# A change to a kernel

A Trainium2 kernel in raw Bass for eight cores. Each change is traced through the code before it is run; then its result is given, and at the end why.

## The inputs

From the reference program:

~~~python
kernel_name = 'mk_hybrid_d1_jaxref_r8_91c56b'
~~~

The reference program's inputs, by name, type and shape, before any split over the cores:

~~~text
L0_attn_a_x: float32 [16, 256, 128]
L0_attn_a_W_attn: float32 [128, 384]
L0_attn_a_W_proj: float32 [128, 128]
L0_attn_b_W_in: float32 [128, 512]
L0_attn_b_conv_w: float32 [4, 1, 256]
L0_attn_b_conv_b: float32 [256]
L0_attn_b_W_x: float32 [256, 96]
L0_attn_b_W_dt: float32 [64, 256]
L0_attn_b_b_dt: float32 [256]
L0_attn_b_A_log: float32 [256, 16]
L0_attn_b_D: float32 [256]
L0_attn_b_W_out: float32 [256, 128]
L0_ffn_w_freq_real: float32 [128, 128]
L0_ffn_w_freq_imag: float32 [128, 128]
L0_ffn_bias: float32 [128]
~~~

## The kernel

This version passes the check below. Parts that the changes do not touch are left out, as marked.

~~~python
from contextlib import ExitStack
import numpy as np
import concourse.bass as bass
from concourse import mybir
F32 = mybir.dt.float32
BF16 = mybir.dt.bfloat16
ALU = mybir.AluOpType
ACT = mybir.ActivationFunctionType
AX = mybir.AxisListType
NCORES = 8
P = 128
B, T, C = 16 // NCORES, 256, 128
TT = T // P
NH, HS, NL = 16, 8, 64
NP = NH // 2
# ... lines 16 to 18 left out
ZC = NL + HS
VC = 2 * HS
DI, DT = 256, 2
NS, RK, KC = 16, 64, 4
NQ = 2
NU = NS // NQ
PARTS = 3
NBC = 2 * PARTS * NS
# ... lines 27 to 29 left out
SPARE = B - 1
POOL_UNITS = (range(NU), range(NU - 1))
WIDE = 7
EPS = 1e-5
# ... lines 34 to 85 left out
TAB, TABW = table_layout(("ident", P), ("eps", 1), ("one", 1), ("qmask", HH), ("kmask", HH),
                         ("part1", 1), ("part2", 1), ("pick", 2 * NS), ("halfsum", P))
DFT, DFTW = table_layout(("cos", C), ("sin", C), ("nsin", C), ("icos", C), ("insin", C))
def shape_tables():
# ... lines 90 to 100 left out
    put("eps", EPS)
    put("one", 1.0)
    r = np.arange(P)[:, None]
    put("part1", -((r % (PARTS * NS) // NS >= 1) & (r < NBC)).astype(np.float32))
    put("part2", -((r % (PARTS * NS) // NS >= 2) & (r < NBC)).astype(np.float32))
    n = np.arange(2 * NS)[None, :]
    put("pick", (r < NBC) & (r // (PARTS * NS) == n // NS) & (r % NS == n % NS))
    angle = 2 * np.pi * (np.outer(p, p) % C) / C
# ... lines 109 to 111 left out
    put_dft("icos", -0.5 * np.cos(angle) / C)
    put_dft("insin", 0.5 * np.sin(angle) / C)
    return tab, dft
def steps_of(engine):
    for word in ORDER[engine].split():
        step, b = word.split("/")
        step, _, n = step.partition(".")
        yield step, int(b), int(n or 0)
class Link:
    def __init__(self, sem):
        self.sem, self.n = sem, 0
    def __call__(self, eng, ins):
        self.n += 1
        ins.then_inc(self.sem, 1)
        eng.wait_ge(self.sem, self.n)
def hybrid_layer_kernel(nc, x, W_attn, W_proj, W_in, conv_w, conv_b, W_x, W_dt, b_dt, A_log, D, W_out,
                        w_re, w_im, bias, tab, dft, out):
    ctx = ExitStack()
    with ctx:
        def sb(name, shape, dt=F32):
            return ctx.enter_context(nc.sbuf_tensor(name, shape, dt))
        def each(name, shape, dt=F32):
            return [sb(f"{name}_{b}", shape, dt) for b in range(B)]
        tb = sb("tb", [P, TABW])
        df = sb("df", [P, DFTW])
        pick_s = sb("pick_s", [P, 2, NS, P], BF16)
        wqkv = sb("wqkv", [P, 3 * C])
        wproj = sb("wproj", [P, C])
        turned = sb("turned", [P, 1 + DT, P])
        wprojT, woutT = turned[:, 0, :], turned[:, 1:1 + DT, :]
        win = sb("win", [P, 2 * DI])
        convw_b = sb("convw_b", [P, KC, P])
        wconv = sb("wconv", [P, KC, P])
        taps = sb("taps", [P, KC])
        convb, nconvb = sb("convb", [P, DT]), sb("nconvb", [P, DT])
        wx = sb("wx", [P, DT, RK + 2 * NS])
        wxT = sb("wxT", [RK, DT, P])
        wbc = sb("wbc", [P, DT, 2, PARTS, NS])
        wdt = sb("wdt", [RK, DI])
        wxdt = sb("wxdt", [P, DT, DI])
        bdt = sb("bdt", [P, DT])
        negA = sb("negA", [P, DT, NS])
        dskip = sb("dskip", [P, DT])
        ddiag = sb("ddiag", [P, DT, P])
        wout = sb("wout", [P, DT, C])
        wre = sb("wre", [P, P])
        wim = sb("wim", [P, P])
        fT = sb("fT", [P, 2, P])
        ffnM = sb("ffnM", [P, C])
        foldedM = sb("foldedM", [P, 1 + DT, C])
        projM, outM = foldedM[:, 0, :], foldedM[:, 1:1 + DT, :]
        bias_b = sb("bias_b", [P, C])
        idle = sb("idle", [P, 512], BF16)
        def const(name):
            return tb[:, TAB[name][0]:TAB[name][1]]
        def wave(name):
            return df[:, DFT[name][0]:DFT[name][1]]
        ident = const("ident")
        SC = DT * NQ * T
        arena = each("arena", [P, 8 * SC])
# ... lines 172 to 175 left out
        EN = [a.rearrange("p (q t) -> p q t", t=T) for a in part(NP * T)]
        ENT = [a.rearrange("p (q t m) -> p q t m", q=NP, t=TT) for a in part(NP * T)]
        ELT = [a.rearrange("p (t q m) -> p t q m", q=NP, t=TT) for a in part(NP * T)]
# ... lines 179 to 184 left out
        work = each("work", [P, 4 * NP * ZC])
        Kw, Yz, Sz, Gz = ([a[:, n * NP * ZC:(n + 1) * NP * ZC].rearrange("p (q c) -> p q c", c=ZC) for a in work]
# ... lines 187 to 189 left out
        xin = sb("xin", [P, B, TT, C])
        xT = each("xT", [P, T])
        a_xn = each("a_xn", [P, TT, C])
        a_xT = each("a_xT", [P, T])
        xpool = each("xpool", [P, NL])
        qkT = each("qkT", [P, 2, T])
        v1 = each("v1", [P, TT, NH, VC])
        wT = each("wT", [P, 2, P])
        qz = each("qz", [P, HH, NL])
        kz = each("kz", [P, HH, NL])
        klu = each("klu", [P, NL])
        nmaxK, sumK, rsumK = each("nmaxK", [P, NP]), each("sumK", [P, NP]), each("rsumK", [P, NP])
        nmaxN, rsumN = each("nmaxN", [P, NP]), each("rsumN", [P, NP])
        den, rden = each("den", [P, NP]), each("rden", [P, NP])
        nmaxL = each("nmaxL", [P, NH])
        zp = each("zp", [P, NP, 2, VC])
# ... lines 206 to 213 stand in the diff
        u, sres = each("u", [P, DT, T]), each("sres", [P, DT, T])
        spe, delta, du = each("spe", [P, DT, T]), each("delta", [P, DT, T]), each("du", [P, DT, T])
        bcf = each("bcf", [NBC, T])
        bch = each("bch", [NBC, T], BF16)
# ... lines 218 to 227 stand in the diff
        def bank(b, k):
            return PS[:, 4 * b + k, :]
        def pairs(b):
            return banks(b, 2, 2).rearrange("p e (q m) -> p (e q) m", m=P)
        def first_column(j):
            return NL if j == NITER - 1 else 0
        def sem(name):
            return ctx.enter_context(nc.semaphore(name))
        once = """xT_ps xT_ready a_xn_ready a_xT_ps a_xT_ready xpool_ready lm_ps qz_ready klu_ready kz_ready
            k_ps k_ready q_ps q_ready v_ps v_ready K_ps K_sub K_exp K_ready cs_ps den_ready nv_ps w_ready Y0_ps
            wT_ps wT_ready zp_ready Ls_ps y_ps yT_ready proj_ps f_ps x1_ready x1b_ready x2_ready
            m_xn_ready m_xT_ps m_xT_ready x2T_ps x2T_ready v1_ps conv1_ready conv_ps ve_ready ve_cut vgate_ready u_ready
            res_ps re_ready re_cut rgate_ready sres_ready dt_ps spe_ready spe_cut sp_ready delta_ready
            bc_ps bc_hi bc_ready dA_zero ym_ready out_ps g_ps x3_ready x3b_ready x4_ready""".split()
        S = {n: sem(n) for n in once}
        var_ready = [sem(f"var_ready{n}") for n in range(4)]
        rs_ready = [sem(f"rs_ready{n}") for n in range(4)]
# ... lines 245 to 252 stand in the diff
        heads_go = sem("heads_go")
        block = ctx.enter_context(nc.Block())
        @block.sync
        def _(sp):
            sp.dma_start(xin[:, :, :, :], x.rearrange("b (t p) c -> p b t c", p=P)).then_inc(I["x_in"], 16)
            sp.dma_start(tb[:, :], tab).then_inc(I["tab_in"], 16)
            sp.dma_start(wqkv[:, :], W_attn).then_inc(I["qkv_in"], 16)
            for dst, src in ((df[:, :], dft), (wre[:, :], w_re), (wim[:, :], w_im), (wproj[:, :], W_proj),
                             (wout[:, :, :], W_out.rearrange("(t p) c -> p t c", p=P)),
                             (bias_b[:, :], bias.rearrange("(a c) -> a c", a=1).broadcast_to([P, C]))):
                sp.dma_start(dst, src).then_inc(I["ffn_in"], 16)
            for dst, src in ((wx[:, :, :], W_x.rearrange("(t p) r -> p t r", p=P)), (wdt[:, :], W_dt),
                             (win[:, :], W_in),
                             (convw_b[:, :, :], conv_w[:, :, 0:P].rearrange("k a d -> a k d").broadcast_to([P, KC, P])),
                             (negA[:, :, :], A_log.rearrange("(t p) n -> p t n", p=P))):
                sp.dma_start(dst, src).then_inc(I["mamba_in"], 16)
            sp.dma_start(taps[:, :], conv_w[:, :, P:DI].rearrange("k a p -> p (k a)"),
                         allow_slow_non_contiguous=True).then_inc(I["mamba_in"], 16)
            for dst, src in ((convb, conv_b), (bdt, b_dt), (dskip, D)):
                sp.dma_start(dst[:, :], src.rearrange("(t p) -> p t", p=P),
                             allow_slow_non_contiguous=True).then_inc(I["mamba_in"], 16)
            for b in range(B):
                sp.wait_ge(S["x4_ready"], b + 1)
                sp.dma_start(out[b].rearrange("(t p) c -> p t c", p=P), x4[b][:, :, :]).then_inc(I["x_out"], 16)
            sp.wait_ge(I["x_out"], 16 * B)
        @block.tensor
        def _(pe):
            def turn(dst, src, done):
                for t in range(TT):
                    mm = pe.transpose(dst[:, t * P:(t + 1) * P], src[:, t, :], ident)
                mm.then_inc(done, 1)
            def project(dst, *terms):
                for t in range(TT):
                    for n, (xT, w) in enumerate(terms):
                        mm = pe.matmul(dst[:, t * C:(t + 1) * C], xT[:, t * P:(t + 1) * P], w,
                                       start=(n == 0), stop=(n == len(terms) - 1))
                return mm
            def keep_busy(dst, n):
                for _ in range(n):
                    pe.matmul(dst[:, :], idle[:, 0:P], idle[:, :], start=True, stop=True)
            def turn_x(b, _):
                turn(bank(b, 3), xin[:, b], S["xT_ps"])
            def turn_xn(b, _):
# ... lines 296 to 298 left out
                for k in range(2):
                    for t in range(TT):
                        mm = pe.transpose(bank(b, k)[:, t * P:(t + 1) * P], a_xn[b][:, t, :], ident)
                mm.then_inc(S["a_xT_ps"], 1)
            def landmarks(b):
                pe.wait_ge(I["qkv_in"], 16)
                pe.wait_ge(S["xpool_ready"], b + 1)
                pe.wait_ge(S["xT_ready"], b + 1)
                for n in range(2):
                    mm = pe.matmul(bank(b, 2 + n)[:, 0:NL], wqkv[:, n * C:(n + 1) * C], xpool[b][:, :],
                                   start=True, stop=True)
                mm.then_inc(S["lm_ps"], 1)
            def k_rows(b):
                pe.wait_ge(S["a_xT_ready"], b + 1)
                pe.matmul(bank(b, 0)[:, 0:T], wqkv[:, C:2 * C], a_xT[b][:, :], start=True, stop=True
                          ).then_inc(S["k_ps"], 1)
            def q_rows(b):
                pe.matmul(bank(b, 1)[:, 0:T], wqkv[:, 0:C], a_xT[b][:, :], start=True, stop=True
                          ).then_inc(S["q_ps"], 1)
            def v_rows(b, _):
                pe.wait_ge(S["k_ready"], b + 1)
                project(bank(b, 0), (a_xT[b], wqkv[:, 2 * C:3 * C])).then_inc(S["v_ps"], 1)
# ... lines 321 to 346 left out
            def turn_N(b, j):
                pe.wait_ge(E["N_exp"][b], j + 1)
                for s in range(2):
                    for i in range(2):
                        for t in range(TT):
# ... lines 352 to 354 left out
            def column_sums(b, _):
                pe.wait_ge(S["K_ready"], b + 1)
                pe.wait_ge(E["NT_out"][b], 1)
                pe.matmul(bank(b, 0), const("halfsum"), Kw[b][:, :, 0:NL], start=True, stop=True
                          ).then_inc(S["cs_ps"], 1)
            def N_values(b, _):
                pe.wait_ge(E["NT_out"][b], 2)
                pe.wait_ge(E["NT_out_v"][b], 2)
                for g in range(2):
                    for t in range(TT):
                        for c in range(4):
                            q = 4 * g + c
                            mm = pe.matmul(bank(b, 1)[32 * c:32 * c + 32, g * P:(g + 1) * P],
                                           v1[b][:, t, 2 * q:2 * q + 2, :], ENT[b][:, q, t, :],
                                           start=(t == 0), stop=(t == TT - 1))
# ... lines 370 to 375 left out
            def by_head(b, lhs, rhs, c0, done):
                order = [(s, 4 * s + p) for p in range(4) for s in range(2)]
                order += [(1 - s, 4 * s + p) for p in range(4) for s in range(2)]
                pe.sem_inc(heads_go, 1)
                for s, q in order:
                    h = slice(s * NL, (s + 1) * NL)
                    mm = pe.matmul(pairs(b)[h, q, c0:ZC], lhs[b][h, q, 0:NL], rhs[b][h, q, c0:ZC],
                                   start=True, stop=True)
                mm.then_inc(done, 1)
            def first_Y(b, _):
                keep_busy(bank(b, 2), IDLE["Y0"][b])
                pe.wait_ge(S["w_ready"], b + 1)
                by_head(b, Kw, Kw, 0, S["Y0_ps"])
            def square(b, j):
                pe.wait_ge(E["Y_ready"][b], j + 1)
                keep_busy(bank(b, 2), IDLE["square"][NITER * b + j])
                by_head(b, Yz, Yz, 0, E["sq_ps"][b])
# ... lines 393 to 399 stand in the diff
                    pe.wait_ge(S["den_ready"], b + 1)
                    pe.wait_ge(S["w_ready"], b + 1)
                    if b == SPARE:
                        pe.wait_ge(I["projM_sb"], 1)
                        pe.wait_ge(I["dt_sb"], 1)
                else:
                    pe.wait_ge(E["LT_out"][b], t)
                pe.sem_inc(heads_go, 1)
                for s in range(2):
# ... lines 409 to 422 left out
            def L_sums(b, _):
                pe.wait_ge(E["LT_out"][b], TT)
# ... lines 425 to 436 left out
            def turn_m(b, _):
                keep_busy(bank(b, 0), IDLE["norm"][b])
                pe.wait_ge(S["m_xn_ready"], b + 1)
                turn(bank(b, 0), m_xn[b], S["m_xT_ps"])
            def conv(b, _):
# ... lines 442 to 444 left out
                if b == 0:
                    pe.wait_ge(I["wconv_ready"], 1)
# ... lines 447 to 459 left out
            def turn_x2(b, _):
                pe.wait_ge(S["x2_ready"], b + 1)
                turn(bank(b, 1), x2[b], S["x2T_ps"])
# ... lines 463 to 478 left out
            def pick(b, k, s):
                for n in range(NQ):
                    mm = pe.matmul(bank(b, 1)[:, n * T:(n + 1) * T], pick_s[:, s, NQ * k + n, :], bcs[b][:, :],
                                   start=True, stop=True)
                return mm
            def pick_b(b, k):
# ... lines 485 to 489 left out
                pick(b, k, 0).then_inc(E["b_ps"][b], 1)
            def pick_c(b, k):
                pe.wait_ge(E["dBu_ready"][b], k + 1)
                pick(b, k, 1).then_inc(E["c_ps"][b], 1)
# ... lines 494 to 516 left out
            def turn_weights(b, _):
                pe.wait_ge(I["ffn_in"], 16 * NFFN)
                pe.wait_ge(I["mamba_in"], 16 * NMAMBA)
# ... lines 520 to 523 left out
                    pe.transpose(bank(SPARE, 1)[:, (1 + d) * P:(2 + d) * P], wout[:, d, :], ident)
                for d in range(DT):
                    pe.transpose(bank(SPARE, 0)[0:RK, (2 + d) * P:(3 + d) * P], wx[:, d, 0:RK], ident)
                re, im = bank(SPARE, 0)[:, 0:P], bank(SPARE, 0)[:, P:2 * P]
                pe.matmul(re, wre[:, :], wave("cos"), start=True, stop=False)
                pe.matmul(re, wim[:, :], wave("sin"), start=False, stop=True)
                pe.matmul(im, wim[:, :], wave("cos"), start=True, stop=False)
                pe.matmul(im, wre[:, :], wave("nsin"), start=False, stop=True).then_inc(I["turned_ps"], 1)
            def fold_back(b, _):
# ... lines 533 to 543 stand in the diff
                for d in range(DT):
                    mm = pe.matmul(bank(SPARE, 0)[:, (1 + d) * P:(2 + d) * P], woutT[:, d, :], ffnM[:, :],
                                   start=True, stop=True)
                mm.then_inc(I["projM_ps"], 1)
            def landmarks_k_q(b, _):
                landmarks(b)
                k_rows(b)
                q_rows(b)
            pe.wait_ge(I["idle_ready"], 1)
            keep_busy(bank(1, 2), IDLE["x"][0])
            pe.wait_ge(I["tab_in"], 16)
            pe.wait_ge(I["x_in"], 16)
# ... lines 556 to 558 left out
                     first_ffn, "norm": turn_m, "conv": conv, "res": residual, "x2T": turn_x2, "delta": delta_rows, "bc":
                     bc_rows, "b": pick_b, "c": pick_c, "sum": sum_states, "out": project_out, "g": second_ffn,
                     "turn_weights": turn_weights, "fold_back": fold_back, "fold_projections": fold_projections}
            for step, b, n in steps_of("PE"):
                steps[step](b, n)
        @block.scalar
        def _(act):
            act.preload_act_table_set("natural_log_exp_and_others")
            def copy(dst, src, scale=1.0):
# ... lines 568 to 583 stand in the diff
            def a_xT_out(b, _):
                act.wait_ge(S["a_xT_ps"], b + 1)
                copy(a_xT[b][:, :], bank(b, 0)[:, 0:T], scale=-0.5).then_inc(S["a_xT_ready"], 1)
            def klu_out(b):
                act.wait_ge(S["lm_ps"], b + 1)
                copy(klu[b][:, :], bank(b, 3)[:, 0:NL], scale=-0.5 / POOLED).then_inc(S["klu_ready"], 1)
            def k_out(b):
                act.wait_ge(S["k_ps"], b + 1)
                copy(qkT[b][:, 1, :], bank(b, 0)[:, 0:T]).then_inc(S["k_ready"], 1)
            def q_out(b, _):
                act.wait_ge(S["q_ps"], b + 1)
                copy(qkT[b][:, 0, :], bank(b, 1)[:, 0:T]).then_inc(S["q_ready"], 1)
# ... lines 596 to 602 stand in the diff
                act.wait_ge(S["K_sub"], b + 1)
                act.activation(Kw[b][:, :, 0:NL], Kw[b][:, :, 0:NL], ACT.Exp).then_inc(S["K_exp"], 1)
            def N_exp(b, j):
                act.wait_ge(E["N_max"][b], j + 1)
                for n in range(4):
                    s, i = n // 2, n % 2
                    ins = act.activation(EN[b][:, 4 * s + 2 * j + i, :], bank(b, 2 * j + s)[:, i * T:(i + 1) * T],
                                         ACT.Exp, bias=nmaxN[b][:, 4 * j + n:4 * j + n + 1])
                ins.then_inc(E["N_exp"][b], 1)
            def NT_out(b, j):
                act.wait_ge(E["NT_ps"][b], j + 1)
                copy(ENT[b][:, 2 * j:2 * j + 2, :, :], bank(b, 2 * j).rearrange("p (i t m) -> p i t m", i=2, t=TT)
                     ).then_inc(E["NT_out"][b], 1)
            def Y_in_G(b, j):
                act.wait_ge(E["Y_ready"][b], j + 1)
                c0 = first_column(j)
                copy(Gz[b][:, :, c0:ZC], Yz[b][:, :, c0:ZC], scale=Y_IN_G).then_inc(E["Yc_ready"][b], 1)
            def L_exp(b, t):
# ... lines 621 to 623 left out
                act.activation(EL[b], EL[b], ACT.Exp).then_inc(E["L_exp"][b], 1)
            def LT_out(b, t):
                act.wait_ge(E["LT_ps"][b], t + 1)
                copy(ELT[b][:, t, :, :].rearrange("p (e q) m -> p e (q m)", e=2), banks(b, 0, 2)
                     ).then_inc(E["LT_out"][b], 1)
            def wT_out(b, _):
                act.wait_ge(S["wT_ps"], b + 1)
                copy(wT[b][:, :, :], bank(b, 1)[:, 0:T].rearrange("p (g m) -> p g m", g=2)).then_inc(S["wT_ready"], 1)
            def m_xT_out(b, _):
                act.wait_ge(S["m_xT_ps"], b + 1)
                copy(xpT[b][:, KC - 1:], bank(b, 0)[:, 0:T], scale=-0.5).then_inc(S["m_xT_ready"], 1)
            def x2T_out(b, _):
                act.wait_ge(S["x2T_ps"], b + 1)
                copy(x2T[b][:, :], bank(b, 1)[:, 0:T]).then_inc(S["x2T_ready"], 1)
            def gate(g, cut, done, b):
                act.wait_ge(S[cut], b + 1)
                act_link(act, act.activation(g[b][:, :, :], g[b][:, :, :], ACT.Ln, bias=const("one")))
                act.activation(g[b][:, :, :], g[b][:, :, :], ACT.Exp, scale=-1.0).then_inc(S[done], 1)
# ... lines 642 to 645 left out
            def v_exp(b, _):
                act.wait_ge(S["conv_ps"], b + 1)
                act.activation(vgate[b][:, 0, :], bank(b, 2)[:, 0:T], ACT.Exp, scale=-1.0, bias=nconvb[:, 0:1])
                act.wait_ge(S["conv1_ready"], b + 1)
                act.activation(vgate[b][:, 1, :], conv1[b][:, :], ACT.Exp, scale=-1.0).then_inc(S["ve_ready"], 1)
            def res_exp(b, _):
                act.wait_ge(S["res_ps"], b + 1)
                act.activation(rgate[b][:, :, :], bank(b, 3).rearrange("p (d t) -> p d t", t=T), ACT.Exp, scale=-1.0
                               ).then_inc(S["re_ready"], 1)
            def sp_exp(b, _):
                act.wait_ge(S["dt_ps"], b + 1)
                for d in range(DT):
                    ins = act.activation(spe[b][:, d, :], bank(b, 0)[:, d * T:(d + 1) * T], ACT.Exp,
                                         bias=bdt[:, d:d + 1])
                ins.then_inc(S["spe_ready"], 1)
            def sp_log(b, _):
                act.wait_ge(S["spe_cut"], b + 1)
                act.activation(spe[b][:, :, :], spe[b][:, :, :], ACT.Ln, bias=const("one")).then_inc(S["sp_ready"], 1)
            def bc_out(b, _):
                act.wait_ge(S["bc_ps"], b + 1)
                copy(bch[b][:, :], bank(b, 1)[0:NBC, 0:T]).then_inc(S["bc_hi"], 1)
            def decay(b, k):
# ... lines 668 to 671 left out
                for d in range(DT):
                    for n in range(NQ):
                        ins = act.activation(dA[b][:, k % 2, d, n, 1:T], delta[b][:, d, 1:T], ACT.Exp,
                                             scale=negA[:, d, NQ * k + n:NQ * k + n + 1])
                ins.then_inc(E["dA_ready"][b], 1)
            def c_out(b, k):
                act.wait_ge(E["c_ps"][b], k + 1)
                if k >= 2:
                    act.wait_ge(E["hc_ready"][b], k - 1)
# ... lines 681 to 691 stand in the diff
                copy(wxT[:, :, :], bank(SPARE, 0)[0:RK, 2 * P:4 * P].rearrange("p (d c) -> p d c", d=DT))
                copy(turned[:, :, :], bank(SPARE, 1)[:, 0:3 * P].rearrange("p (n c) -> p n c", n=3)
                     ).then_inc(I["turned_sb"], 1)
# ... lines 695 to 703 stand in the diff
                copy(foldedM[:, :, :], bank(SPARE, 0)[:, 0:3 * P].rearrange("p (n c) -> p n c", n=3)
                     ).then_inc(I["projM_sb"], 1)
            def landmarks_k(b, _):
                klu_out(b)
                k_out(b)
            act.wait_ge(I["tab_in"], 16)
            steps = {"x": x_out_of_psum, "rstd0": rstd_0, "xn": a_xT_out, "landmarks": landmarks_k, "q": q_out, "v":
                     v_out, "K_exp": K_exp, "N": N_exp, "NT": NT_out, "Yc": Y_in_G, "L_sub": L_exp, "LT":
                     LT_out, "w": wT_out, "proj": rstd_1, "stats": rstd_2, "norm": m_xT_out, "conv": v_exp, "v_gate":
                     v_gate, "res": res_exp, "x2T": x2T_out, "res_gate": res_gate, "delta": sp_exp, "bc": bc_out, "soft":
                     sp_log, "decay": decay, "c": c_out, "out": rstd_3, "turn_weights": turned_out, "fold_back":
                     folded_out, "fold_projections": projections_out}
            for step, b, n in steps_of("ACT"):
# ... lines 717 to 740 stand in the diff
                                   win[:, 0:P].unsqueeze(1).broadcast_to([P, KC, P]), ALU.mult)
                for d in range(DT):
                    for s in range(2):
                        pool.tensor_copy(wbc[:, d, s, :, :], wx[:, d, RK + s * NS:RK + (s + 1) * NS].unsqueeze(1)
                                         .broadcast_to([P, PARTS, NS]))
                pool.tensor_tensor(ddiag[:, :, :], ident.unsqueeze(1).broadcast_to([P, DT, P]),
                                   spread(dskip[:, :], P), ALU.mult).then_inc(I["wconv_ready"], 1)
            def landmark_keys(b, _):
                pool.wait_ge(S["klu_ready"], b + 1)
                pool.tensor_tensor(kz[b][:, :, :], klu[b][:, :].unsqueeze(1).broadcast_to([P, HH, NL]),
                                   spread(const("kmask"), NL), ALU.mult).then_inc(S["kz_ready"], 1)
            def Y_less_S(b, j):
                pool.wait_ge(E["Yc_ready"][b], j + 1)
                pool.wait_ge(E["S_ready"][b], j + 1)
                c0 = first_column(j)
                pool.tensor_tensor(Gz[b][:, :, c0:ZC], Gz[b][:, :, c0:ZC], Sz[b][:, :, c0:ZC], ALU.subtract
                                   ).then_inc(E["G_ready"][b], 1)
            def biased(b, dst, src, ready, done):
                pool.wait_ge(I["ffn_in"], 16 * NFFN)
                pool.wait_ge(S[ready], b + 1)
                pool.tensor_tensor(dst[b][:, :, :], src[b][:, :, :], bias_b[:, :].unsqueeze(1).broadcast_to([P, TT, C]),
                                   ALU.add).then_inc(S[done], 1)
# ... lines 763 to 766 left out
            def times_c(b, k):
# ... lines 768 to 771 left out
                pool.tensor_tensor(hc[b][:, k % 2].rearrange("p d n t -> p d (n t)"),
                                   hst[b][:, k % 2].rearrange("p d n t -> p d (n t)"),
                                   c_sb[b][:, k % 2].rearrange("p n t -> p (n t)").unsqueeze(1)
                                   .broadcast_to([P, DT, NQ * T]), ALU.mult).then_inc(E["hc_ready"][b], 1)
            def biased_1(b, _):
                biased(b, x1b, x1, "x1_ready", "x1b_ready")
            def biased_3(b, _):
                biased(b, x3b, x3, "x3_ready", "x3b_ready")
            pool.wait_ge(I["tab_in"], 16)
# ... lines 781 to 783 left out
                steps[step](b, n)
        @block.vector
        def _(dve):
            def spread(ap, n):
                return ap.unsqueeze(2).broadcast_to([ap.shape[0], ap.shape[1], n])
            def statistics(tiles, s, m, done):
                for t, rows in enumerate(tiles):
                    ins = dve.bn_stats(s[:, t, :], rows)
                dve_link(dve, ins)
# ... lines 793 to 810 stand in the diff
                dve.wait_ge(S["a_xT_ps"], b + 1)
                dve.tensor_reduce(xpool[b][:, :], bank(b, 1)[:, 0:T].rearrange("p (l r) -> p l r", r=POOLED),
                                  AX.X, ALU.add).then_inc(S["xpool_ready"], 1)
            def landmark_queries(b, _):
                dve.wait_ge(S["lm_ps"], b + 1)
                dve.tensor_tensor(qz[b][:, :, :], bank(b, 2)[:, 0:NL].unsqueeze(1).broadcast_to([P, HH, NL]),
                                  spread(const("qmask"), NL), ALU.mult).then_inc(S["qz_ready"], 1)
            def K_less_max(b, _):
                dve.wait_ge(S["K_ps"], b + 1)
                sc = banks(b, 2, 2)[:, :, 0:4 * NL].rearrange("p s (i m) -> p s i m", m=NL)
                mx = nmaxK[b][:, :].rearrange("p (s i) -> p s i", s=2)
                dve_link(dve, dve.tensor_reduce(mx, sc, AX.X, ALU.max, negate=True))
                dve.tensor_tensor(Kw[b][:, :, 0:NL].rearrange("p (s i) m -> p s i m", s=2), sc,
                                  mx.unsqueeze(3).broadcast_to([P, 2, 4, NL]), ALU.add).then_inc(S["K_sub"], 1)
# ... lines 825 to 829 left out
            def NT_out(b, j):
                dve.wait_ge(E["NT_ps"][b], j + 1)
                dve.tensor_copy(ENT[b][:, 4 + 2 * j:6 + 2 * j, :, :],
                                bank(b, 2 * j + 1).rearrange("p (i t m) -> p i t m", i=2, t=TT)
                                ).then_inc(E["NT_out_v"][b], 1)
            def K_softmax(b, _):
                dve.wait_ge(S["K_exp"], b + 1)
                dve_link(dve, dve.tensor_reduce(sumK[b][:, :], Kw[b][:, :, 0:NL], AX.X, ALU.add))
                dve_link(dve, dve.reciprocal(rsumK[b][:, :], sumK[b][:, :]))
                dve.tensor_tensor(Kw[b][:, :, 0:NL], Kw[b][:, :, 0:NL], spread(rsumK[b][:, :], NL), ALU.mult
                                  ).then_inc(S["K_ready"], 1)
            def denominators(b, _):
                dve.wait_ge(S["cs_ps"], b + 1)
                dve_link(dve, dve.tensor_reduce(den[b][:, :], bank(b, 0).rearrange("p (q m) -> p q m", m=NL),
                                                AX.X, ALU.max))
                dve.reciprocal(rden[b][:, :], den[b][:, :]).then_inc(S["den_ready"], 1)
            def N_rows(b, _):
                dve.wait_ge(S["nv_ps"], b + 1)
                nv = bank(b, 1)[:, T:T + NP * 2 * VC].rearrange("p (q c) -> p q c", c=2 * VC)
                for s in range(2):
                    h = slice(s * NL, (s + 1) * NL)
                    ins = dve.reciprocal(rsumN[b][h, :], nv[h, :, s * VC + HS])
                dve_link(dve, ins)
                for s in range(2):
                    h = slice(s * NL, (s + 1) * NL)
                    ins = dve.tensor_tensor(Kw[b][h, :, NL:ZC], nv[h, :, s * VC:s * VC + HS],
                                            spread(rsumN[b][h, :], HS), ALU.mult)
                ins.then_inc(S["w_ready"], 1)
            def first_Y(b, _):
                dve.wait_ge(S["Y0_ps"], b + 1)
                dve.tensor_tensor(Yz[b][:, :, :], pairs(b)[:, :, 0:ZC], spread(rden[b][:, :], ZC), ALU.mult
                                  ).then_inc(E["Y_ready"][b], 1)
            def S_of_square(b, j):
                dve.wait_ge(E["sq_ps"][b], j + 1)
                dve.scalar_tensor_tensor(out=Sz[b][:, :, :], in0=Yz[b][:, :, :], scalar=Y_IN_S,
                                         in1=pairs(b)[:, :, 0:ZC], op0=ALU.mult, op1=ALU.add
                                         ).then_inc(E["S_ready"][b], 1)
            def next_Y(b, j):
                dve.wait_ge(E["cube_ps"][b], j + 1)
                dve.wait_ge(E["G_ready"][b], j + 1)
                if j < NITER - 1:
                    dve.scalar_tensor_tensor(out=Yz[b][:, :, :], in0=pairs(b)[:, :, 0:ZC], scalar=SS_IN_Y,
                                             in1=Gz[b][:, :, :], op0=ALU.mult, op1=ALU.add
                                             ).then_inc(E["Y_ready"][b], 1)
                else:
                    for s in range(2):
                        h = slice(s * NL, (s + 1) * NL)
                        ins = dve.scalar_tensor_tensor(out=zp[b][h, :, 0, s * HS:(s + 1) * HS],
                                                       in0=pairs(b)[h, :, NL:ZC], scalar=SS_IN_Y,
                                                       in1=Gz[b][h, :, NL:ZC], op0=ALU.mult, op1=ALU.add)
                    ins.then_inc(S["zp_ready"], 1)
# ... lines 881 to 885 left out
            def L_less_max(b, t):
# ... lines 887 to 889 left out
                dve.tensor_tensor(EL[b], L_flat(b), spread(nmaxL[b][:, :], NL), ALU.add).then_inc(E["L_sub"][b], 1)
            def L_rows(b, _):
                dve.wait_ge(S["Ls_ps"], b + 1)
                dve_link(dve, dve.reciprocal(rsumL[b][:, :], bank(b, 0)[:, 0:T]))
            def attended(b, _):
                dve.wait_ge(S["y_ps"], b + 1)
                dve.tensor_tensor(yT[b][:, :], bank(b, 1)[:, 0:T], rsumL[b][:, :], ALU.mult).then_inc(S["yT_ready"], 1)
            def add_rows(b, dst, src, k, ready, done):
                dve.wait_ge(S[ready], b + 1)
                dve.tensor_tensor(dst[b][:, :, :], src, bank(b, k)[:, 0:T].rearrange("p (t c) -> p t c", c=C), ALU.add
# ... lines 900 to 911 stand in the diff
                add_rows(b, x1, xin[:, b], 2, "proj_ps", "x1_ready")
                stats_of(1, b, x1)
            def first_ffn(b, _):
                ffn(1, b, x2, x1b, 3, ("f_ps", "x1b_ready"), "x2_ready")
            def mamba_stats(b, _):
# ... lines 917 to 923 stand in the diff
                dve.tensor_scalar(g[b][:, :, :], g[b][:, :, :], LN_MOST, None, ALU.min).then_inc(S[done], 1)
            def convolve(b, _):
                dve.wait_ge(I["mamba_in"], 16 * NMAMBA)
                dve.wait_ge(S["v1_ps"], b + 1)
                dve_link(dve, dve.tensor_scalar(conv1[b][:, :], bank(b, 0)[:, 0:T], taps[:, 0:1], convb[:, 1:2],
                                                ALU.mult, ALU.add))
                for k in range(1, KC):
                    ins = dve.scalar_tensor_tensor(out=conv1[b][:, :], in0=bank(b, 0)[:, k:k + T],
                                                   scalar=taps[:, k:k + 1], in1=conv1[b][:, :],
                                                   op0=ALU.mult, op1=ALU.add)
                    if k < KC - 1:
                        dve_link(dve, ins)
                ins.then_inc(S["conv1_ready"], 1)
# ... lines 937 to 940 left out
            def silu_v(b, _):
                dve.wait_ge(S["vgate_ready"], b + 1)
                dve.scalar_tensor_tensor(out=u[b][:, 0, :], in0=bank(b, 2)[:, 0:T], scalar=convb[:, 0:1],
                                         in1=vgate[b][:, 0, :], op0=ALU.add, op1=ALU.mult)
                dve.tensor_tensor(u[b][:, 1, :], conv1[b][:, :], vgate[b][:, 1, :], ALU.mult).then_inc(S["u_ready"], 1)
            def silu_res(b, _):
                dve.wait_ge(S["rgate_ready"], b + 1)
                dve.tensor_tensor(sres[b][:, :, :], bank(b, 3).rearrange("p (d t) -> p d t", t=T), rgate[b][:, :, :],
                                  ALU.mult).then_inc(S["sres_ready"], 1)
            def cut_delta(b, _):
                cut(b, spe, "spe_ready", "spe_cut")
            def split_bc(b, _):
                dve.wait_ge(S["bc_hi"], b + 1)
                dve_link(dve, dve.scalar_tensor_tensor(out=bcf[b][:, :], in0=bch[b][:, :],
                                                       scalar=const("part1")[0:NBC, :], in1=bank(b, 1)[0:NBC, 0:T],
                                                       op0=ALU.mult, op1=ALU.add))
                dve_link(dve, dve.tensor_copy(bch[b][:, :], bcf[b][:, :]))
                dve.scalar_tensor_tensor(out=bcs[b][0:NBC, :], in0=bch[b][:, :], scalar=const("part2")[0:NBC, :],
                                         in1=bcf[b][:, :], op0=ALU.mult, op1=ALU.add).then_inc(S["bc_ready"], 1)
            def softplus(b, _):
                dve.wait_ge(S["sp_ready"], b + 1)
                for d in range(DT):
                    ins = dve.scalar_tensor_tensor(out=delta[b][:, d, :], in0=bank(b, 0)[:, d * T:(d + 1) * T],
                                                   scalar=bdt[:, d:d + 1], in1=spe[b][:, d, :],
                                                   op0=ALU.add, op1=ALU.max)
                ins.then_inc(S["delta_ready"], 1)
                dve.wait_ge(S["delta_ready"], b + 1)
                dve_link(dve, dve.tensor_tensor(du[b][:, :, :], delta[b][:, :, :], u[b][:, :, :], ALU.mult))
            def driven(b):
                return banks(b, 2, 2).rearrange("p d (n t) -> p d n t", t=T)
            def drive(b, k):
# ... lines 972 to 976 left out
                dve.tensor_tensor(driven(b), bank(b, 1).rearrange("p (n t) -> p n t", t=T).unsqueeze(1)
                                  .broadcast_to([P, DT, NQ, T]),
                                  du[b][:, :, :].unsqueeze(2).broadcast_to([P, DT, NQ, T]), ALU.mult
                                  ).then_inc(E["dBu_ready"][b], 1)
            def scan(b, k):
# ... lines 982 to 989 left out
                dve.tensor_tensor_scan(flat(hst[b][:, k % 2]), flat(dA[b][:, k % 2]), flat(driven(b)), 0.0,
                                       ALU.mult, ALU.add
                                       ).then_inc(E["h_ready"][b], 1)
            def last_times_c(b, k):
# ... lines 994 to 996 left out
                dve.tensor_tensor(hc[b][:, k % 2].rearrange("p d n t -> p d (n t)"),
                                  hst[b][:, k % 2].rearrange("p d n t -> p d (n t)"),
                                  bank(b, 1).unsqueeze(1).broadcast_to([P, DT, NQ * T]), ALU.mult
                                  ).then_inc(E["last_hc"][b], 1)
            def gated(b, _):
                dve.wait_ge(E["sum_ps"][b], NU)
                dve.wait_ge(S["sres_ready"], b + 1)
                dve.tensor_tensor(ym[b][:, :, :], bank(b, 0).rearrange("p (d t) -> p d t", t=T), sres[b][:, :, :],
                                  ALU.mult).then_inc(S["ym_ready"], 1)
            def second_ffn_stats(b, _):
                add_rows(b, x3, x2[b][:, :, :], 1, "out_ps", "x3_ready")
                stats_of(3, b, x3)
            def second_ffn(b, _):
                ffn(3, b, x4, x3b, 2, ("g_ps", "x3b_ready"), "x4_ready")
            def first_norm(b, _):
                normalise(a_xn[b], xin[:, b], mv0, rs0, b * TT, S["a_xn_ready"])
# ... lines 1013 to 1019 stand in the diff
                     "cube": next_Y, "L": L_max, "L_sub": L_less_max, "L_sums": L_rows, "L_values": attended, "proj": first_ffn_stats, "ffn1": first_ffn, "stats": mamba_stats, "norm": mamba_norm,
                     "conv": convolve, "cut_v": cut_v, "u": silu_v, "cut_res": cut_res, "sres": silu_res, "delta":
                     cut_delta, "bc": split_bc, "soft": softplus, "drive": drive, "scan": scan, "hc": last_times_c,
                     "gated": gated, "out": second_ffn_stats, "ffn2": second_ffn}
            for step, b, n in steps_of("DVE"):
                steps[step](b, n)
_INS = ['L0_attn_a_x', 'L0_attn_a_W_attn', 'L0_attn_a_W_proj', 'L0_attn_b_W_in', 'L0_attn_b_conv_w',
        'L0_attn_b_conv_b', 'L0_attn_b_W_x', 'L0_attn_b_W_dt', 'L0_attn_b_b_dt', 'L0_attn_b_A_log',
        'L0_attn_b_D', 'L0_attn_b_W_out', 'L0_ffn_w_freq_real', 'L0_ffn_w_freq_imag', 'L0_ffn_bias']
def kernel(**inputs):
# ... lines 1030 to 1038 left out
    for name, a in arrays.items():
        shards = _np.split(a, NCORES) if name == "L0_attn_a_x" else [a] * NCORES
        for core, shard in zip(cores, shards):
            core[f"in_{name}"] = shard
        args.append(nc.dram_tensor(f"in_{name}", shards[0].shape, _mybir.dt.from_np(a.dtype), kind="ExternalInput").ap())
    args.append(nc.dram_tensor("out_x", (B, T, C), F32, kind="ExternalOutput").ap())
# ... lines 1045 to 1047 left out
~~~

## The check

Each version is built for the chip and then run in the instruction-level simulator with its race detector on. The run must end, and the outputs must be finite and agree with the reference within bounds. A version can fail by a data race, a semaphore race, a deadlock, NaN or inf, wrong values, a read of memory that it has not written, or a refusal by the build. The simulator fills memory that was never written with NaN and refuses most reads of bytes that still belong to an earlier tile.

## Change 1, to the kernel above

~~~diff
--- before.py
+++ after.py
@@ -206,8 +206,8 @@
         heads_one = sb("heads_one", [P, 3, VC])
         rsumL = each("rsumL", [P, T])
         yT = each("yT", [P, T])
-        x1, x1b, x2, x3, x3b, x4 = (each(n, [P, TT, C]) for n in ("x1", "x1b", "x2", "x3", "x3b", "x4"))
-        m_xn = each("m_xn", [P, TT, C])
+        x1, x1b, x2, m_xn = (each(n, [P, TT, C]) for n in ("x1", "x1b", "x2", "m_xn"))
+        x3, x3b, x4 = x1, x1b, m_xn
         x2T = each("x2T", [P, T])
         xpT = each("xpT", [P, KC - 1 + T])
         conv1 = each("conv1", [P, T])
@@ -218,10 +218,13 @@
         bcs = each("bcs", [P, T], BF16)
         c_sb = each("c_sb", [P, 2, NQ, T])
         ym = each("ym", [P, DT, T])
-        st0, mv0, rs0 = sb("st0", [P, B * TT, 6]), sb("mv0", [P, B * TT, 2]), sb("rs0", [P, 4, B * TT])
+        st0, mv0 = sb("st0", [P, B * TT, 6]), sb("mv0", [P, B * TT, 2])
+        chains, rs0 = sb("chains", [P, 4 * B * TT, 9]), sb("rs0", [P, B * TT, 4])
+        newton0 = chains[:, 0:B * TT, :]
         st = [None] + [each(f"st{n}", [P, TT, 6]) for n in (1, 2, 3)]
         mv = [None] + [each(f"mv{n}", [P, TT, 2]) for n in (1, 2, 3)]
-        rs = [None] + [each(f"rs{n}", [P, 4, TT]) for n in (1, 2, 3)]
+        newton = [None] + [[chains[:, (B * n + b) * TT:(B * n + b + 1) * TT, :] for b in range(B)] for n in (1, 2, 3)]
+        rs = [None] + [each(f"rs{n}", [P, TT, 4]) for n in (1, 2, 3)]
         PS = ctx.enter_context(nc.psum_tensor("PS", [P, 8, 512], F32))
         def banks(b, first, n=1):
             return PS[:, 4 * b + first:4 * b + first + n, :]
@@ -245,8 +248,8 @@
         often = """N_ps N_max N_exp NT_ps NT_out NT_out_v Y_ready Yc_ready sq_ps S_ready G_ready cube_ps L_ps L_max L_sub L_exp
             LT_ps LT_out c_ps b_ps c_ready dA_ready dBu_ready h_ready hc_ready last_hc sum_ps""".split()
         E = {n: [sem(f"{n}{b}") for b in range(B)] for n in often}
-        setup = """x_in tab_in qkv_in ffn_in mamba_in x_out pick_ready filled zeros_ready wconv_ready idle_ready
-            turned_ps turned_sb M_ps M_sb projM_ps projM_sb dt_folded dt_sb expA negA_ready""".split()
+        setup = """x_in tab_in qkv_in ffn_in mamba_in x_out newton_ready zeros_ready wconv_ready idle_ready
+            turned_ps turned_sb folds_ps M_sb projM_ps projM_sb dt_sb""".split()
         I = {n: sem(n) for n in setup}
         NFFN, NMAMBA = 6, 9
         dve_link, act_link = Link(sem("dve_link")), Link(sem("act_link"))
@@ -393,7 +396,7 @@
             def cube(b, j):
                 pe.wait_ge(E["S_ready"][b], j + 1)
                 keep_busy(bank(b, 2), IDLE["cube"][NITER * b + j])
-                by_head(b, Sz, Sz, first_column(j), E["cube_ps"][b])
+                by_head(b, Sz, Sz, 0, E["cube_ps"][b])
             def L_scores(b, t):
                 if t == 0:
                     pe.wait_ge(S["kz_ready"], b + 1)
@@ -533,11 +536,11 @@
                 pe.wait_ge(I["turned_sb"], 1)
                 pe.matmul(bank(SPARE, 0)[:, 0:P], fT[:, 0, :], wave("icos"), start=True, stop=False)
                 pe.matmul(bank(SPARE, 0)[:, 0:P], fT[:, 1, :], wave("insin"), start=False, stop=True
-                          ).then_inc(I["M_ps"], 1)
+                          ).then_inc(I["folds_ps"], 1)
                 for d in range(DT):
                     mm = pe.matmul(bank(SPARE, 1)[:, d * DI:(d + 1) * DI], wxT[:, d, :], wdt[:, :],
                                    start=True, stop=True)
-                mm.then_inc(I["dt_folded"], 1)
+                mm.then_inc(I["folds_ps"], 1)
             def fold_projections(b, _):
                 pe.wait_ge(I["M_sb"], 1)
                 pe.matmul(bank(SPARE, 0)[:, 0:P], wprojT, ffnM[:, :], start=True, stop=True)
@@ -568,16 +571,19 @@
                 return act.activation(dst, src, ACT.Copy, scale=scale)
             def first_rstd(n, b, r, var):
                 act.wait_ge(var_ready[n], b + 1)
-                act_link(act, act.activation(r[:, 0, :], var, ACT.Ln, bias=const("eps")))
-                act.activation(r[:, 1, :], r[:, 0, :], ACT.Exp, scale=-0.5).then_inc(rs_ready[n], 1)
+                if n == 0:
+                    act.wait_ge(I["newton_ready"], 2)
+                act_link(act, act.activation(r[:, :, 8], var, ACT.Ln, bias=const("eps")))
+                act.activation(r[:, :, 2:5], r[:, :, 8:9].broadcast_to([P, r.shape[1], 3]), ACT.Exp, scale=-0.5
+                               ).then_inc(rs_ready[n], 1)
             def rstd_0(b, _):
-                first_rstd(0, 0, rs0, mv0[:, :, 1])
+                first_rstd(0, 0, newton0, mv0[:, :, 1])
             def rstd_1(b, _):
-                first_rstd(1, b, rs[1][b], mv[1][b][:, :, 1])
+                first_rstd(1, b, newton[1][b], mv[1][b][:, :, 1])
             def rstd_2(b, _):
-                first_rstd(2, b, rs[2][b], mv[2][b][:, :, 1])
+                first_rstd(2, b, newton[2][b], mv[2][b][:, :, 1])
             def rstd_3(b, _):
-                first_rstd(3, b, rs[3][b], mv[3][b][:, :, 1])
+                first_rstd(3, b, newton[3][b], mv[3][b][:, :, 1])
             def x_out_of_psum(b, _):
                 act.wait_ge(S["xT_ps"], b + 1)
                 copy(xT[b][:, :], bank(b, 3)[:, 0:T]).then_inc(S["xT_ready"], 1)
@@ -596,7 +602,7 @@
             def v_out(b, _):
                 act.wait_ge(S["v_ps"], b + 1)
                 if b == 0:
-                    act.wait_ge(I["zeros_ready"], 1)
+                    act.wait_ge(I["zeros_ready"], 2)
                 copy(v1[b][:, :, :, 0:HS].rearrange("p t h d -> p (t h) d"),
                      bank(b, 0)[:, 0:T].rearrange("p (t d) -> p t d", d=HS)).then_inc(S["v_ready"], 1)
             def K_exp(b, _):
@@ -681,11 +687,9 @@
                 copy(c_sb[b][:, k % 2, :, :], bank(b, 1).rearrange("p (n t) -> p n t", t=T)
                      ).then_inc(E["c_ready"][b], 1)
             def mamba_weights():
-                act.activation(negA[:, :, :], negA[:, :, :], ACT.Exp).then_inc(I["expA"], 1)
-                act.wait_ge(I["expA"], 1)
+                act_link(act, act.activation(negA[:, :, :], negA[:, :, :], ACT.Exp))
                 copy(negA[:, :, :], negA[:, :, :], scale=-1.0)
-                copy(nconvb[:, :], convb[:, :], scale=-1.0).then_inc(I["negA_ready"], 1)
-                act.wait_ge(I["negA_ready"], 1)
+                act_link(act, copy(nconvb[:, :], convb[:, :], scale=-1.0))
             def turned_out(b, _):
                 act.wait_ge(I["turned_ps"], 1)
                 copy(fT[:, :, :], bank(SPARE, 0)[:, 0:2 * P].rearrange("p (n c) -> p n c", n=2))
@@ -695,9 +699,9 @@
                 act.wait_ge(I["mamba_in"], 16 * NMAMBA)
                 mamba_weights()
             def folded_out(b, _):
-                act.wait_ge(I["M_ps"], 1)
+                act.wait_ge(I["folds_ps"], 1)
                 copy(ffnM[:, :], bank(SPARE, 0)[:, 0:P]).then_inc(I["M_sb"], 1)
-                act.wait_ge(I["dt_folded"], 1)
+                act.wait_ge(I["folds_ps"], 2)
                 copy(wxdt[:, :, :], bank(SPARE, 1).rearrange("p (d e) -> p d e", d=DT)).then_inc(I["dt_sb"], 1)
             def projections_out(b, _):
                 act.wait_ge(I["projM_ps"], 1)
@@ -717,24 +721,26 @@
                 steps[step](b, n)
         @block.gpsimd
         def _(pool):
+            pool.memset(chains[:, :, :], 0.0).then_inc(I["newton_ready"], 1)
+            pool.wait_ge(I["newton_ready"], 1)
+            pool.memset(chains[:, :, 6:7], -3.0).then_inc(I["newton_ready"], 1)
             for b in range(B):
                 pool.memset(v1[b][:, :, :, :], 1.0)
                 pool.memset(zp[b][:, :, :, :], 0.0)
                 pool.memset(xpT[b][:, :], 0.0)
                 ins = pool.memset(bcs[b][:, :], 0.0)
             ins = pool.memset(heads_one[:, :, :], 0.0)
-            ins.then_inc(I["filled"], 1)
-            pool.wait_ge(I["filled"], 1)
+            ins.then_inc(I["zeros_ready"], 1)
+            pool.wait_ge(I["zeros_ready"], 1)
             pool.memset(heads_one[0:NL, 0:3:2, 0:HS], YS)
             ins = pool.memset(heads_one[NL:P, 0:3:2, HS:VC], YS)
             ins.then_inc(I["zeros_ready"], 1)
-            pool.wait_ge(I["zeros_ready"], 1)
+            pool.wait_ge(I["zeros_ready"], 2)
             def spread(ap, n):
                 return ap.unsqueeze(2).broadcast_to([ap.shape[0], ap.shape[1], n])
             def pickers(b, _):
                 for s in range(2):
-                    ins = pool.tensor_copy(pick_s[:, s, :, :], spread(const("pick")[:, s * NS:(s + 1) * NS], P))
-                ins.then_inc(I["pick_ready"], 1)
+                    pool.tensor_copy(pick_s[:, s, :, :], spread(const("pick")[:, s * NS:(s + 1) * NS], P))
             def mamba_weights(b, _):
                 pool.wait_ge(I["mamba_in"], 16 * NMAMBA)
                 pool.tensor_tensor(wconv[:, :, :], convw_b[:, :, :],
@@ -793,18 +799,19 @@
                 for t in range(len(tiles)):
                     ins = dve.bn_aggr(m[:, t, :], s[:, t, :])
                 ins.then_inc(done, 1)
-            def refine(n, b, r, var):
+            def refine(n, b, r, c, var):
+                dve.wait_ge(var_ready[n], b + 1)
+                ins = dve.tensor_scalar(c[:, :, 1], var, EPS, None, ALU.add)
                 dve.wait_ge(rs_ready[n], b + 1)
-                dve_link(dve, dve.scalar_tensor_tensor(out=r[:, 2, :], in0=var, scalar=EPS, in1=r[:, 1, :],
-                                                       op0=ALU.add, op1=ALU.mult))
-                dve_link(dve, dve.tensor_tensor(r[:, 0, :], r[:, 2, :], r[:, 1, :], ALU.mult))
-                dve_link(dve, dve.scalar_tensor_tensor(out=r[:, 3, :], in0=r[:, 0, :], scalar=3.0, in1=r[:, 1, :],
-                                                       op0=ALU.subtract, op1=ALU.mult))
+                dve_link(dve, ins)
+                for t in range(c.shape[1]):
+                    ins = dve.tensor_tensor_scan(r[:, t, :], c[:, t, 0:4], c[:, t, 4:8], 0.0, ALU.mult, ALU.add)
+                dve_link(dve, ins)
             def stats_of(n, b, src):
                 statistics([src[b][:, t, :] for t in range(TT)], st[n][b], mv[n][b], var_ready[n])
             def normalise(dst, src, m, r, t0, done):
                 for t in range(TT):
-                    ins = dve.tensor_scalar(dst[:, t, :], src[:, t, :], m[:, t0 + t, 0:1], r[:, 3, t0 + t:t0 + t + 1],
+                    ins = dve.tensor_scalar(dst[:, t, :], src[:, t, :], m[:, t0 + t, 0:1], r[:, t0 + t, 3:4],
                                             ALU.subtract, ALU.mult)
                 ins.then_inc(done, 1)
             def pool_rows(b, _):
@@ -900,12 +907,12 @@
                                   ).then_inc(S[done], 1)
                 dve.wait_ge(S[done], b + 1)
             def ffn(n, b, dst, src, k, ps, done):
-                refine(n, b, rs[n][b], mv[n][b][:, :, 1])
+                refine(n, b, rs[n][b], newton[n][b], mv[n][b][:, :, 1])
                 for r in ps:
                     dve.wait_ge(S[r], b + 1)
                 for t in range(TT):
                     ins = dve.scalar_tensor_tensor(out=dst[b][:, t, :], in0=bank(b, k)[:, t * C:(t + 1) * C],
-                                                   scalar=rs[n][b][:, 3, t:t + 1], in1=src[b][:, t, :],
+                                                   scalar=rs[n][b][:, t, 3:4], in1=src[b][:, t, :],
                                                    op0=ALU.mult, op1=ALU.add)
                 ins.then_inc(S[done], 1)
             def first_ffn_stats(b, _):
@@ -917,7 +924,7 @@
                 dve.wait_ge(S["x2_ready"], b + 1)
                 stats_of(2, b, x2)
             def mamba_norm(b, _):
-                refine(2, b, rs[2][b], mv[2][b][:, :, 1])
+                refine(2, b, rs[2][b], newton[2][b], mv[2][b][:, :, 1])
                 normalise(m_xn[b], x2[b], mv[2][b], rs[2][b], 0, S["m_xn_ready"])
             def cut(b, g, ready, done):
                 dve.wait_ge(S[ready], b + 1)
@@ -1013,7 +1020,7 @@
             dve.memset(idle[:, :], 0.0).then_inc(I["idle_ready"], 1)
             dve.wait_ge(I["x_in"], 16)
             statistics([xin[:, b, t, :] for b in range(B) for t in range(TT)], st0, mv0, var_ready[0])
-            refine(0, 0, rs0, mv0[:, :, 1])
+            refine(0, 0, rs0, newton0, mv0[:, :, 1])
             dve.wait_ge(I["tab_in"], 16)
             steps = {"xn": first_norm, "pool": pool_rows, "landmarks": landmark_queries, "K": K_less_max, "N": N_max,
                      "K_sum": K_softmax, "NT": NT_out, "sums": denominators, "w": N_rows, "Y0": first_Y, "S": S_of_square,
~~~

### Trace

1. The diff, hunk by hunk:
 - Tiles: x3, x3b and x4 become names for x1, x1b and m_xn.
 - Statistics: `chains` [P, 16, 9] is added, with views newton0 and newton[n][b]. The rs tiles turn from [P, 4, n] to [P, n, 4].
 - Semaphores: pick_ready, filled, M_ps, dt_folded, expA and negA_ready go. newton_ready and folds_ps come.
 - PE: `cube` computes from column 0 on every trip. Both fold increments go to folds_ps.
 - ACT: first_rstd writes columns 8 and 2:5 of a chain and waits for newton_ready 2 when n is 0. v_out waits for zeros_ready 2. The negA work uses act_link. folded_out waits for folds_ps 1, then 2.
 - Pool: two memsets of chains are added. The fills increment zeros_ready twice. pickers loses its increment.
 - DVE: refine becomes one tensor_scalar and a scan per row block. normalise and ffn read index 3 of the last dim.

2. x3 over x1. Could x1 still be wanted when add_rows writes x3? Readers of x1 are bn_stats on DVE, which is linked, and Pool's `biased_1`, which increments x1b_ready. DVE's ffn(1) waits for x1b_ready b+1 before x2, and add_rows for x3 reads x2. Both readers have finished.

3. x3b over x1b. The reader is ffn(1) on DVE, which increments x2_ready. mamba_stats has `dve.wait_ge(S["x2_ready"], b + 1)` ahead of x3, and Pool's biased_3 waits for x3_ready. That chain orders the overwrite.

4. x4 over m_xn. The reader is PE's turn_m, and the writer is ffn(3) behind g_ps. The second FFN is a later PE product, and matmuls complete in program order, so g_ps stands for the transposes too. The output DMA reads x4 after x4_ready. The alias holds.

5. cube from column 0. S_of_square writes `Sz[b][:, :, :]` in full, so on the last trip columns 0:64 are defined. The output is pairs(b)[..., 0:ZC], the region used on trips before the last. next_Y's final branch reads only NL:ZC. Extra work, same values.

6. Slices of chains, with B=2 and TT=2. newton0 is 0:4. n=1 gives 4:6 and 6:8, n=2 gives 8:10 and 10:12, n=3 gives 12:14 and 14:16. They are disjoint and fill 16 rows, at 9 columns each.

7. Scan arithmetic. The data are c0=0, c1=v+eps, c2=c3=y for the multiplier and c4=y, c5=0, c6=-3, c7=0 for the addend. State 0 is 0·0+y = y. State 1 is y(v+eps). State 2 is y²(v+eps)-3. State 3 is that times y. The old code gave (r0-3)·y with r0=(v+eps)y·y, which is the same quantity, and the -0.5 scales elsewhere still fit. Index `3:4` of r is state 3. The fp32 SBUF operands are in the form of the existing scan call.

8. ACT's writes into chains. Column 8 and columns 2:5 come after `act.wait_ge(I["newton_ready"], 2)` for n=0. Later calls for n=1..3 follow in ACT's program after that wait, provided rstd0 comes first in ORDER. ORDER is left out, but all b=0 work needs xn. The Ln to Exp dependence is kept by act_link.

9. DVE's write into chains. refine now begins:
 `dve.wait_ge(var_ready[n], b + 1)`
 `ins = dve.tensor_scalar(c[:, :, 1], var, EPS, None, ALU.add)`
 The wait for rs_ready, which carries ACT's knowledge of newton_ready, comes only after this instruction. What orders the first call, c = newton0 = chains[:, 0:4, :], against Pool's `pool.memset(chains[:, :, :], 0.0)`? DVE's program up to there is memset of idle, `dve.wait_ge(I["x_in"], 16)`, statistics with its dve_link, and the var_ready[0] wait. x_in is raised by SP's first DMA, and SP waits for nothing of Pool before issuing it. var_ready[0] is raised by DVE's own bn_aggr. dve_link is DVE's own. None of these descends from Pool, and Pool waits for nothing from DVE before its memset. The printed line numbers cover DVE's whole start: first_norm ends at 1012 and the hunk starts at 1013 with the idle memset, so no hidden wait fits.

10. Is the overlap real? The memset covers all 9 columns of all 16 rows on 128 partitions, and column 1 of rows 0:4 is inside. Both are writes. If the memset landed last, v+eps would become 0 and the state would be -3y. The Trainium skill's overview calls engines independent processors with semaphores as the only order between them. The DMA latency makes the usual timing benign, but that is no ordering. The second memset touches column 6 only and does not meet column 1.

11. Later refine calls (n=1..3) also write column 1 early, but DVE has by then waited for rs_ready[0], which ACT raised after newton_ready 2. Those are ordered, so only the first call is exposed.

12. refine's link. `dve_link(dve, ins)` attaches the increment to the tensor_scalar and waits after the rs_ready wait. The scan reads c1 after that wait, and columns 2:5 after rs_ready. Columns 0, 5, 6 and 7 come from Pool through ACT's wait. These reads are ordered.

13. Merged semaphores. folds_ps takes 1 after the M matmuls and 2 after the dt ones, both on PE in completion order, so wait 1 means M. For zeros_ready, Pool waits for 1 before its second increment, and v_out waits for 2. newton_ready has the same shape. Other waits on zeros_ready or on removed names could stand in left-out lines, which cannot be judged here.

14. negA. The Exp is linked before the in-place scale. The link on the following copy closes both, since ACT is strict FIFO. pick_ready has no waiter in the printed text, and Pool's wconv_ready is a later increment on that queue.

15. Weighing: aliases, arithmetic, slices and merged semaphores hold in the printed code. The first refine's write of column 1 against the Pool memset has no path between them on any schedule, and it is met near the start of the run. The forecast is that the race detector reports this write pair in `chains`. The remaining doubt is whether the detector judges by ordering or by actual overlap in time.

Verdict before the run: it fails with a data race (chance of passing: 12 in 100).

### Result

The version failed with a data race.

~~~text
RaceCondition: Single-core race (core 0)
WRITE(chains) without proper synchronization with prior op WRITE(chains) which is Pool instruction #5, but this WRITE is only synchronized with Pool instructions through #4.
Prior Instruction I-1424 :  PL Memset out=[dt.float32@chains_set:[[144, 128], [1, 144]]] mode=Const constant=0  update:S[newton_ready]++1
Current Instruction I-1576 : DVE TensorScalarPtr wait:S[var_ready0]>=1 out=[dt.float32@chains_set+1:[[144, 128], [9, 4]]] in=[dt.float32@mv0_set+1:[[8, 128], [2, 4]], 0.00001] op0=AluOpType.add reverse0=False op1=AluOpType.bypass reverse1=False apply_transpose=False is_tensor_scalar_addr=False is_scalar_tensor_tensor=False is_tensor_tensor_scan=False negate_second_output=False  update:S[dve_link]++1
~~~

## Trying a fix

Step 9 found this fault. The prior write, Pool #5, is the zero fill of `chains`, which raises `newton_ready`. The current one is DVE's first tensor_scalar in `refine`, offset +1 with [9, 4], waiting only for `var_ready0`. DVE needs its own wait on `newton_ready`.

~~~diff
--- before.py
+++ after.py
@@ -1021,4 +1021,5 @@
             dve.wait_ge(I["x_in"], 16)
             statistics([xin[:, b, t, :] for b in range(B) for t in range(TT)], st0, mv0, var_ready[0])
+            dve.wait_ge(I["newton_ready"], 2)
             refine(0, 0, rs0, newton0, mv0[:, :, 1])
             dve.wait_ge(I["tab_in"], 16)
~~~

Count 2 follows both Pool memsets, so every later DVE access to `chains` is ordered after them. Pool waits for nothing from DVE before raising it, so no deadlock arises. What remains is the unordered pair of DVE's column 1 and ACT's columns 8 and 2:5, which share no bytes but interleave, and anything in left-out lines that rests on the merged semaphores. Both look less likely than a pass. Chance of passing: 85 in 100.

The patched version passed the check.

The run confirms that waiting for count 2 before the first `refine` clears the reported race; the patched version was not run on a chip. The patch cures the fault and adds no more order than the scan's later reads of Pool's columns need. The early tensor_scalar ahead of the `rs_ready` wait stays, so no part of the change is given up. The unordered DVE and ACT writes to separate columns of `chains` drew no report. The printed code shows no second place to mend.

## Why change 1 failed

The deciding rule, from the Trainium skill's overview page, is that engines run independently and are ordered only through semaphores. Before the change there was no `chains`, and `refine` waited for `rs_ready` ahead of its first write.

On a chip the order is open as well. A memset landing last would leave 0 in column 1 and spoil the scan (not run). It has likely finished before the x DMA arrives, but no line ensures it.

The trace in hindsight. Step 9 decided it, and steps 10 and 11 hold: the overlap is real, and only the n == 0 call is exposed.

One remark in step 7 does not hold: the existing scan call takes its second input from PSUM, through `flat(driven(b))`, so it is no precedent for a scan with both inputs in SBUF. Nothing turned on it. Recounted: slices 0:4 to 14:16 fill 16 rows, and the scan ends in ((v+eps)y·y - 3)·y.

Step 8 guessed at ORDER, which is left out, when it put rstd0 first on ACT; step 14's order of `pickers` before `wconv_ready` rests on it too. Step 8's ground that all b=0 work needs xn does not hold: `turn_x` reads only `xin` and the table, and ACT's `x_out_of_psum` waits only for `xT_ps`. The later `first_rstd` calls are ordered without it, since the statistics they wait for come after DVE's first `refine`, which waits for `rs_ready[0]`. Step 13 left other waits in hidden lines open. The patched version differs from the failing one only in the added wait, so the simulator found no fault in these places. On step 15's doubt, the message speaks of missing synchronisation and not of two writes that met in time.

To carry over. When a change moves a write ahead of the wait that used to precede it, and into a buffer that another engine now fills at the start, check that some wait before the first such write descends from that fill.
